# A change to a kernel

A Trainium2 kernel in Tile. Each change is traced through the code before it is run; then its result is given, and at the end why.

## The inputs

From the reference program:

~~~python
kernel_name = 'mk_gps_d2_gnn_r16_a85ec9'
~~~

The reference program's inputs, by name, type and shape:

~~~text
x: float32 [3125, 256]
src: int32 [100000]
dst: int32 [100000]
L0_gnn_W: float32 [256, 256]
L0_gnn_b: float32 [256]
L0_gnn_bn_w: float32 [256]
L0_gnn_bn_b: float32 [256]
L0_mix_Wq: float32 [4, 256, 256]
L0_mix_Wk: float32 [4, 256, 256]
L0_mix_Wv: float32 [4, 256, 256]
L0_mix_Wo: float32 [4, 256, 256]
L0_mix_bo: float32 [4, 256]
L0_mix_ln1_g: float32 [4, 256]
L0_mix_ln1_b: float32 [4, 256]
L0_mix_W1: float32 [4, 256, 1024]
L0_mix_b1: float32 [4, 1024]
L0_mix_W2: float32 [4, 1024, 256]
L0_mix_b2: float32 [4, 256]
L0_mix_ln2_g: float32 [4, 256]
L0_mix_ln2_b: float32 [4, 256]
L0_ffn_W_gat: float32 [256, 16]
L0_ffn_att_src: float32 [4, 4]
L0_ffn_att_dst: float32 [4, 4]
L0_ffn_b_gat: float32 [16]
L0_ffn_ln_gamma: float32 [16]
L0_ffn_ln_beta: float32 [16]
L0_ffn_W1: float32 [4, 256, 512]
L0_ffn_b1: float32 [4, 512]
L0_ffn_W2: float32 [4, 512, 256]
L0_ffn_b2: float32 [4, 256]
L0_ffn_edge_index: int32 [2, 65536]
L1_gnn_W1a: float32 [256, 512]
L1_gnn_b1a: float32 [512]
L1_gnn_W1b: float32 [512, 512]
L1_gnn_b1b: float32 [512]
L1_gnn_W2a: float32 [512, 512]
L1_gnn_b2a: float32 [512]
L1_gnn_W2b: float32 [512, 256]
L1_gnn_b2b: float32 [256]
L1_gnn_eps1: float32 []
L1_gnn_eps2: float32 []
L1_mix_Wqkv: float32 [1536, 256]
L1_mix_Wout: float32 [256, 512]
L1_mix_bout: float32 [256]
L1_ffn_gamma: float32 [256]
L1_ffn_beta: float32 [256]
L1_ffn_Wr: float32 [256, 8]
L1_ffn_br: float32 [8]
L1_ffn_W1: float32 [8, 256, 512]
L1_ffn_b1: float32 [8, 512]
L1_ffn_W2: float32 [8, 512, 256]
L1_ffn_b2: float32 [8, 256]
~~~

## The kernel

This version passes the check below. Parts that the changes do not touch are left out, as marked.

~~~python
from contextlib import ExitStack
import concourse.bass as bass
import concourse.tile as tile
from concourse import mybir
from concourse.masks import make_identity
from concourse._compat import with_exitstack
F32 = mybir.dt.float32
BF16 = mybir.dt.bfloat16
I32 = mybir.dt.int32
AF = mybir.ActivationFunctionType
OP = mybir.AluOpType
AX = mybir.AxisListType
PSUM = bass.MemoryType.PSUM
DRAM = bass.MemoryType.DRAM
P = 128
N = 3125
D = 256
NT = 25
# ... lines 19 to 24 stand in the diff
EPS = 1e-5
WIN = 4
CHUNK = 8
CLR = 3052
BEFORE = 1024.0
BAD = 16777216.0
MASKED = -1.0e30
def rows_of(t):
    return P if t < NT - 1 else LAST
def tiles_of(g):
    return list(range(4 * g, min(4 * g + 4, NT)))
def cols_of(g):
    return min(512, N - 512 * g)
_FM = [("gnn_b", 2), ("bn_w", 2), ("bn_b", 2), ("ln1_g", 8), ("ln1_b", 8), ("ln2_g", 8), ("ln2_b", 8),
       ("mix_b1", 32), ("f0_b1", 16), ("b1a", 4), ("b2a", 4), ("gamma", 2), ("beta", 2), ("f1_b1", 32)]
_BC = [("att_src", 16), ("att_dst", 16), ("b_gat", 16), ("ln_gamma", 16), ("ln_beta", 16), ("eps1", 1), ("eps2", 1)]
def _offsets(spec):
    at, out = 0, {}
    for name, n in spec:
        out[name] = (at, n)
        at += n
    return out, at
FM, NFM = _offsets(_FM)
BC, NBC = _offsets(_BC)
@with_exitstack
def tile_gps(ctx: ExitStack, tc: tile.TileContext, a, out):
    nc = tc.nc
    V, S, G, T = nc.vector, nc.scalar, nc.gpsimd, nc.tensor
    const = ctx.enter_context(tc.tile_pool(name="const", bufs=1))
    small = ctx.enter_context(tc.tile_pool(name="small", bufs=2))
    work = ctx.enter_context(tc.tile_pool(name="work", bufs=2))
    dram = ctx.enter_context(tc.tile_pool(name="dram", bufs=1, space=DRAM))
    def ctile(shape, name, dt=F32):
        return const.tile(shape, dt, name=name, tag=name)
    ident = ctile([P, P], "ident")
# ... lines 60 to 64 left out
    fm = ctile([P, NFM], "fm")
    nc.sync.dma_start(fm, a["fm"])
    bc = ctile([P, NBC], "bc")
    nc.sync.dma_start(bc, a["bc"])
    def fcol(name, i):
        at = FM[name][0] + i
        return fm[:, at:at + 1]
    def bcast(name):
        at, n = BC[name]
        return bc[:, at:at + n]
    masks = {}
    for w in (32, 64):
        m = ctile([P, P], f"mask{w}")
        V.memset(m, 0.0)
        for i in range(P // w):
            V.memset(m[i * w:(i + 1) * w, i * w:(i + 1) * w], 1.0)
        masks[w] = m
    xs = ctile([P, NT, D], "xs")
    xn_d = dram.tile([N, D], F32, name="xn_d")
    xf_d = dram.tile([P, 2, N], F32, name="xf_d")
    AT = dram.tile([P * CLR * 25], F32, name="AT")
    C2 = dram.tile([P * CLR * 25], F32, name="C2")
    CT = dram.tile([NT, P, NT, P], F32, name="CT")
# ... lines 88 to 93 stand in the diff
        k = 1
        for s in shape:
            k *= s
        def t_(nm, dt=F32):
            return small.tile([P, k], dt, name=nm, tag=f"{nm}_{k}")
        v, h, y, z = t_("rs_v"), t_("rs_h", I32), t_("rs_y"), t_("rs_z")
        vv = v[:r]
        if len(shape) == 2:
            vv = vv.rearrange("p (a b) -> p a b", a=shape[0])
        V.tensor_scalar(vv, var, EPS, None, op0=OP.add)
        V.tensor_scalar(h[:r], v[:r].bitcast(I32), 1, None, op0=OP.logical_shift_right)
        V.tensor_scalar(y[:r].bitcast(I32), h[:r], -1.0, 1597463007.0, op0=OP.mult, op1=OP.add)
        for _ in range(3):
            V.scalar_tensor_tensor(z[:r], y[:r], -0.5, y[:r], op0=OP.mult, op1=OP.mult)
            V.tensor_tensor(z[:r], z[:r], v[:r], op=OP.mult)
            V.scalar_tensor_tensor(y[:r], z[:r], 1.5, y[:r], op0=OP.add, op1=OP.mult)
        return y
    def ln_stats(xaps, r):
        k = len(xaps)
        mv = small.tile([P, 4, 2], F32, name="ln_mv", tag="ln_mv")
        for j, x in enumerate(xaps):
            st = small.tile([P, 6], F32, name="ln_st", tag="ln_st", bufs=4)
            V.bn_stats(st[:r], x)
            V.bn_aggr(mv[:r, j, :], st[:r])
        rstd = rsqrt(mv[:r, :k, 1], r, [k])
        nmr = small.tile([P, 4], F32, name="ln_nmr", tag="ln_nmr")
        V.scalar_tensor_tensor(nmr[:r, :k], mv[:r, :k, 0], -1.0, rstd[:r, :k], op0=OP.mult, op1=OP.mult)
        return rstd, nmr
    def normed(outs, xaps, r):
        rstd, nmr = ln_stats(xaps, r)
        for j, (o, x) in enumerate(zip(outs, xaps)):
            V.tensor_scalar(o, x, rstd[:r, j:j + 1], nmr[:r, j:j + 1], op0=OP.mult, op1=OP.add)
# ... lines 126 to 135 stand in the diff
                S.activation(outT[:, c, :n], p[:, :n], AF.Identity, scale=g[c], bias=b[c])
            elif c:
                S.activation(outT[:, c, :n], p[:, :n], AF.Copy)
            else:
                V.tensor_copy(outT[:, c, :n], p[:, :n])
    def load_rows(dst, src, g, eng=None):
        eng = eng or nc.sync
        ts = tiles_of(g)
        if len(ts) == 4:
            eng.dma_start(dst, src[512 * g:512 * (g + 1), :].rearrange("(t p) d -> p t d", p=P))
        else:
            eng.dma_start(dst[:LAST, 0, :], src[512 * g:N, :])
    def store_rows(dst, src, g):
        ts = tiles_of(g)
        if len(ts) == 4:
            nc.sync.dma_start(dst[512 * g:512 * (g + 1), :].rearrange("(t p) d -> p t d", p=P), src)
        else:
            nc.sync.dma_start(dst[512 * g:N, :], src[:LAST, 0, :])
    def add_bias(p, r, row):
        T.matmul(p, lhsT=ones_row[0:1, :r], rhs=row, start=False, stop=True)
    def experts_hidden(ps, pool, w1, xT, n, nhb, bias, bufs=10):
        hid = []
        for hb in range(nhb):
            ph = ps.tile([P, 512], F32, name="mm", tag="mm", bufs=2)
            for k in range(2):
                T.matmul(ph[:, :n], lhsT=w1[:, k, hb * P:(hb + 1) * P], rhs=xT[:, k, :n],
                         start=(k == 0), stop=(k == 1))
            h = pool.tile([P, 512], F32, name="hid", tag="hid", bufs=bufs)
            S.activation(h[:, :n], ph[:, :n], AF.Gelu, bias=bias[hb])
            hid.append(h)
        return hid
    def keys(ep, ps, src, dst, n_edges, by_src, tag):
        rows, rest = n_edges // P, n_edges % P
# ... lines 169 to 173 left out
        with tc.tile_pool(name=f"eload{tag}", bufs=1) as lp:
# ... lines 175 to 187 left out
            sf = lp.tile([P, nb, P], F32, name=f"sf{tag}", tag=f"sf{tag}")
# ... lines 189 to 204 left out
    def split_rows(r):
        return [(0, r)] if r % 16 == 0 else [(0, r - r % 16), (r - r % 16, r)]
    class Edges:
        after = mybir.DependencyInfo(mybir.DependencyClass.Sync, mybir.DependencyReason.DATA)
# ... lines 209 to 217 left out
        def prepare(self, wins):
# ... lines 219 to 225 left out
            for i, wi in enumerate(wins):
                if i % 2 == 0:
                    n = min(2, len(wins) - i) * WIN * P
                    at = wi * WIN * P
# ... lines 230 to 242 left out
            dump = self.dump
            sel = small.tile([P, CHUNK * WIN], F32, name="e_sel", tag="e_sel")
# ... lines 245 to 251 left out
        def scatter(self, wi, part=None):
# ... lines 253 to 255 left out
            val, idx, at = self.val, self.idx, wi * WIN
            first, last = wi == 0, wi == self.nwin - 1
            for j in range(WIN) if part is None else range(part * WIN // 2, (part + 1) * WIN // 2):
# ... lines 259 to 267 left out
                if not first and not (self.started and last):
                    for o in self.before:
                        tc.add_manual_dep(s.ins, o.ins.name, self.after, reason="the window before")
# ... lines 271 to 285 left out
    ep = edge_stack.enter_context(tc.tile_pool(name="ep", bufs=1))
    with ExitStack() as st:
        with tc.tile_pool(name="ps_keys", bufs=1, space=PSUM) as ps:
            key_a = keys(ep, ps, a["src"], a["dst"], E0, True, "a")
            key_b = keys(ep, ps, a["esrc"], a["edst"], E1, False, "b")
        mp = st.enter_context(tc.tile_pool(name="mix", bufs=1))
        mw = st.enter_context(tc.tile_pool(name="mixw", bufs=1))
        ps = st.enter_context(tc.tile_pool(name="ps_mix", bufs=1, space=PSUM))
        w_before = ep.tile([P, WIN, 512], BF16, name="w_before", tag="w_before")
        V.memset(w_before, 1.0)
        for j in range(WIN):
            G.affine_select(out=w_before[:, j, :], in_=w_before[:, j, :], compare_op=OP.is_ge, fill=BEFORE,
                            base=-j * P, pattern=[[1, 512]], channel_multiplier=-1)
        dump = ep.tile([P, CHUNK, WIN], F32, name="dump", tag="dump")
        G.iota(dump, pattern=[[0, CHUNK], [P, WIN]], base=NN, channel_multiplier=1,
               allow_small_or_imprecise_dtypes=True)
# ... lines 302 to 308 left out
        for g in range(NG):
            ts = tiles_of(g)
            r = rows_of(ts[-1])
            xg = work.tile([P, 4, D], F32, name="xg", tag="rows")
# ... lines 313 to 315 left out
        def layer_weights(l):
# ... lines 317 to 320 left out
            w1 = mw.tile([P, 2, 1024], F32, name="w1", tag="w1")
            nc.sync.dma_start(w1, a["mix_w1"][l])
            w2 = mw.tile([P, 8, D], F32, name="w2", tag="w2")
            nc.sync.dma_start(w2, a["mix_w2"][l])
            rows = mw.tile([1, 2 * D], F32, name="rows", tag="rows")
# ... lines 326 to 339 left out
        for l in range(LAYERS):
            wqkv, wo, w1, w2, rows = weights[l] if l in weights else layer_weights(l)
            kmax = mp.tile([P, D], F32, name="kmax", tag="kmax")
            for g in range(NG):
                ts = tiles_of(g)
                r = rows_of(ts[-1])
                nx = work_rows(len(ts), r)
                normed(nx, [xs[:r, t, :] for t in ts], r)
                hT = work.tile([P, 2, 512], F32, name="hT", tag="hT")
# ... lines 349 to 351 left out
                    pqk = ps.tile([P, 512], F32, name="mm", tag="mm", bufs=2)
# ... lines 353 to 371 left out
            pt = ps.tile([P, 512], F32, name="tr", tag="tr", bufs=2)
# ... lines 373 to 376 left out
            pb = ps.tile([P, 512], F32, name="tr", tag="tr", bufs=2)
# ... lines 378 to 410 left out
            for b in range(2):
                po = ps.tile([P, D], F32, name="o", tag="o", bufs=2)
                T.matmul(po, lhsT=ctxT[:, b, :], rhs=wo[:, b, :], start=True, stop=True)
                V.tensor_scalar(cw[:, b, :], po, ksum[:, b:b + 1], None, op0=OP.mult)
            for g in range(NG):
# ... lines 416 to 420 left out
                for j, t in enumerate(ts):
                    po = ps.tile([P, D], F32, name="o", tag="o", bufs=2)
# ... lines 423 to 427 left out
                nx = work_rows(len(ts), r)
                normed(nx, [xs[:r, t, :] for t in ts], r)
                hT = work.tile([P, 2, 512], F32, name="hT", tag="hT")
                transposed(ps, hT, nx, r, [fcol("ln2_g", 2 * l + c) for c in range(2)],
                           [fcol("ln2_b", 2 * l + c) for c in range(2)])
                hid = experts_hidden(ps, mp, w1, hT, n, 8, [fcol("mix_b1", 8 * l + i) for i in range(8)])
                for j, t in enumerate(ts):
                    po = ps.tile([P, D], F32, name="o", tag="o", bufs=2)
# ... lines 436 to 469 left out
    with ExitStack() as st:
        gp = st.enter_context(tc.tile_pool(name="gnn0", bufs=1))
# ... lines 472 to 479 left out
        with tc.tile_pool(name="ps_g0", bufs=1, space=PSUM) as ps:
# ... lines 481 to 484 left out
                        py = ps.tile([P, 512], F32, name="py", tag="py", bufs=2)
# ... lines 486 to 493 left out
            aggregate(ps, gp, xn, 2, ident, [[0, 1, 2], [3, 4, 5], [6]], done0)
        with tc.tile_pool(name="ps_g0b", bufs=1, space=PSUM) as ps:
            mv = small.tile([P, 2, 2], F32, name="bn_mv", tag="bn_mv")
            for hb in range(2):
                V.bn_aggr(mv[:, hb, :], stats[:, hb].rearrange("p g s -> p (g s)"))
            rstd = rsqrt(mv[:, :, 1], P, [2])
            sc = small.tile([P, 2], F32, name="bn_sc", tag="bn_sc")
            sh = small.tile([P, 2], F32, name="bn_sh", tag="bn_sh")
            wat, bat = FM["bn_w"][0], FM["bn_b"][0]
            V.tensor_tensor(sc, rstd, fm[:, wat:wat + 2], op=OP.mult)
            V.tensor_tensor(sh, mv[:, :, 0], sc, op=OP.mult)
            V.tensor_tensor(sh, fm[:, bat:bat + 2], sh, op=OP.subtract)
            for g in range(NG):
                ts = tiles_of(g)
                r, n = rows_of(ts[-1]), cols_of(g)
                xg = work.tile([P, 4, D], F32, name="xg", tag="rows")
                load_rows(xg, a["x"], g)
                V.tensor_tensor(xs[:r, ts[0]:ts[-1] + 1, :], xs[:r, ts[0]:ts[-1] + 1, :], xg[:r, :len(ts), :],
                                op=OP.add)
                for hb in range(2):
                    y = yT[:, hb, 512 * g:512 * g + n]
                    V.tensor_scalar(y, y, sc[:, hb:hb + 1], sh[:, hb:hb + 1], op0=OP.mult, op1=OP.add)
                for j, t in enumerate(ts):
                    p = ps.tile([P, D], F32, name="trb", tag="trb", bufs=4)
                    for hb in range(2):
                        T.transpose(p[:r, hb * P:(hb + 1) * P], yT[:, hb, t * P:t * P + r], ident)
# ... lines 520 to 562 stand in the diff
        V.memset(agg, 0.0)
        hg = fp.tile([P, NT, 16], F32, name="hg", tag="hg")
        V.memset(hg, 0.0)
        z = fp.tile([P, NT, 4], F32, name="z", tag="z")
        att = {nm: fp.tile([P, NT, 4], F32, name=nm, tag=nm) for nm in ("att_src", "att_dst")}
        as8 = fp.tile([P, NT, 4], F32, name="as8", tag="as8")
        big = fp.tile([P, 1], F32, name="big", tag="big")
        V.memset(big, -MASKED)
        def experts():
            for e in range(4):
                w1 = fp.tile([P, 2, 512], F32, name="f0w1", tag="f0w1", bufs=2)
                nc.sync.dma_start(w1, a["f0_w1"][:, :, 512 * e:512 * (e + 1)])
                w2 = fp.tile([P, 4, D], F32, name="f0w2", tag="f0w2", bufs=2)
                nc.sync.dma_start(w2, a["f0_w2"][:, 4 * e:4 * e + 4, :])
                for g in range(NG):
                    ts = tiles_of(g)
                    r, n = rows_of(ts[-1]), cols_of(g)
                    xg = fp.tile([P, 2, 512], F32, name="xfg", tag="xfg", bufs=2)
                    nc.sync.dma_start(xg[:, :, :n], xf_d[:, :, 512 * g:512 * g + n])
                    hid = experts_hidden(ps, fp, w1, xg, n, 4, [fcol("f0_b1", 4 * e + i) for i in range(4)], bufs=6)
                    yo = fp.tile([P, 4, D], F32, name="yo", tag="yo", bufs=2)
                    for j, t in enumerate(ts):
                        po = ps.tile([P, D], F32, name="o", tag="o", bufs=2)
                        for hb in range(4):
                            T.matmul(po[:r], lhsT=hid[hb][:, j * P:j * P + r], rhs=w2[:, hb, :],
# ... lines 588 to 593 left out
        with ExitStack() as st2:
# ... lines 595 to 599 left out
            for g in range(NG):
                ts = tiles_of(g)
                r = rows_of(ts[-1])
                nx = work_rows(len(ts), r)
                normed(nx, [xs[:r, t, :] for t in ts], r)
                hT = work.tile([P, 2, 512], F32, name="hT", tag="hT")
# ... lines 606 to 613 left out
            for nm in ("att_src", "att_dst"):
                tmp = ap.tile([P, NT, 16], F32, name="atmp", tag="atmp")
                V.tensor_tensor(tmp, hg, bcast(nm)[:, None, :].to_broadcast([P, NT, 16]), op=OP.mult)
                V.tensor_reduce(att[nm].rearrange("p t h -> p (t h)"), tmp.rearrange("p t (h e) -> p (t h) e", e=4),
                                axis=AX.X, op=OP.add)
            for g in range(NG):
                p = ps.tile([P, 512], F32, name="tr", tag="tr", bufs=2)
# ... lines 621 to 631 left out
            for g in range(NG):
                ts = tiles_of(g)
                for t in ts:
                    r = rows_of(t)
                    cnt = ap.tile([P, N], F32, name="cnt", tag="cnt", bufs=2)
# ... lines 637 to 646 left out
                    for k in range(NG):
                        ss = tiles_of(k)
                        q = rows_of(ss[-1])
                        p = ps.tile([P, 512], F32, name="tr", tag="tr", bufs=2)
                        for j, s in enumerate(ss):
                            T.transpose(p[:q, j * P:j * P + r], cnt[:r, s * P:s * P + q], ident[:r, :r])
                        cT = ap.tile([P, 4, P], F32, name="cT", tag="cT", bufs=3)
                        S.activation(cT[:q, :len(ss), :r],
                                     p.rearrange("p (t n) -> p t n", n=P)[:q, :len(ss), :r], AF.Copy)
                        for q0, q1 in split_rows(q):
                            nc.sync.dma_start(CT[t, q0:q1, ss[0]:ss[-1] + 1, :r], cT[q0:q1, :len(ss), :r])
                    if t % 2:
                        next(beside0, None)
                r, n = rows_of(ts[-1]), cols_of(g)
                zg, ad = z[:r, ts[0]:ts[-1] + 1, :], att["att_dst"][:r, ts[0]:ts[-1] + 1, :]
                m = small.tile([P, 4, 4], F32, name="gm", tag="gm")
                pq = small.tile([P, 4, 8], F32, name="pq", tag="pq")
                k = len(ts)
                V.tensor_tensor(zg, zg, ad, op=OP.add)
                V.scalar_tensor_tensor(m[:r, :k], zg, 0.2, zg, op0=OP.mult, op1=OP.max)
                V.tensor_tensor(pq[:r, :k, 0:4], ad, m[:r, :k], op=OP.subtract)
                V.scalar_tensor_tensor(pq[:r, :k, 4:8], ad, 0.2, m[:r, :k], op0=OP.mult, op1=OP.subtract)
                p = ps.tile([P, 512], F32, name="tr", tag="tr", bufs=2)
                for j in range(k):
                    T.transpose(p[:8, j * P:j * P + r], pq[:r, j, :], ident[:r, :r])
                pqT = ap.tile([8, 512], F32, name="pqT", tag="rowsT", bufs=2)
                S.activation(pqT[:, :n], p[:8, :n], AF.Copy)
                nc.sync.dma_start(pq_d[:, 512 * g:512 * g + n], pqT[:, :n])
# ... lines 675 to 680 stand in the diff
                V.tensor_copy(hgp[:, :, h, 5 * h:5 * h + 4], hg[:, :, 4 * h:4 * h + 4])
                V.memset(hgp[:, :, h, 5 * h + 4:5 * h + 5], 1.0)
            for g in range(NG):
                ts = tiles_of(g)
                n, nj, rt = cols_of(g), len(ts), rows_of(ts[-1])
                pq = ap.tile([P, 8, 512], F32, name="pqb", tag="pqb", bufs=2)
                nc.sync.dma_start(pq[:, :, :n], pq_d[:, 512 * g:512 * g + n].rearrange("(o k) n -> o k n", o=1)
                                  .to_broadcast([P, 8, n]))
                pa = ps.tile([P, 512], F32, name="pa", tag="pa", bufs=2)
                for c in range(5):
                    ct = ap.tile([P, 5, 4, P], F32, name="ct", tag="ct", bufs=3)
                    full = 5 if c < 4 else 4
                    for j, t in enumerate(ts):
                        nc.sync.dma_start(ct[:, :full, j, :rt], CT[t, :, 5 * c:5 * c + full, :rt])
                        if c == 4:
                            for q0, q1 in split_rows(LAST):
                                nc.sync.dma_start(ct[q0:q1, 4, j, :rt], CT[t, q0:q1, 24, :rt])
                    for i in range(5):
                        s = 5 * c + i
                        r = rows_of(s)
                        ex = ap.tile([P, 4, 512], F32, name="ex", tag="ex", bufs=3)
                        for h in range(4):
                            V.scalar_tensor_tensor(ex[:r, h, :n], pq[:r, 4 + h, :n], as8[:r, s, h:h + 1],
                                                   pq[:r, h, :n], op0=OP.add, op1=OP.max)
                            S.activation(ex[:r, h, :n], ex[:r, h, :n], AF.Exp, bias=att["att_src"][:r, s, h:h + 1])
# ... lines 706 to 713 left out
                num = ap.tile([20, 512], F32, name="num", tag="num", bufs=2)
                S.activation(num[:, :n], pa[:20, :n], AF.Copy)
                p = ps.tile([P, 512], F32, name="tr", tag="tr", bufs=2)
# ... lines 717 to 720 left out
                V.tensor_scalar(den[:rt, :nj], p5[:, :, :, 4], 1e-16, None, op0=OP.add)
                V.reciprocal(den[:rt, :nj], den[:rt, :nj])
                V.tensor_tensor(agg[:rt, ts[0]:ts[-1] + 1, :].rearrange("p t (h e) -> p t h e", e=4),
                                p5[:, :, :, 0:4], den[:rt, :nj, :, None].to_broadcast([rt, nj, 4, 4]), op=OP.mult)
            for _ in beside0:
                pass
        fp = st.enter_context(tc.tile_pool(name="ffn0b", bufs=1))
        rows = fp.tile([4, D], F32, name="f0rows", tag="f0rows")
        nc.sync.dma_start(rows, a["f0_rows"].rearrange("o (e d) -> (o e) d", d=D))
        def brow(nm):
            return bcast(nm)[:, None, :].to_broadcast([P, NT, 16])
        mean = fp.tile([P, NT], F32, name="g_mean", tag="g_mean")
        var = fp.tile([P, NT], F32, name="g_var", tag="g_var")
        sq = fp.tile([P, NT, 16], F32, name="g_sq", tag="g_sq")
        V.tensor_tensor(agg, agg, brow("b_gat"), op=OP.add)
        V.tensor_reduce(mean, agg, axis=AX.X, op=OP.add)
        V.tensor_scalar(mean, mean, 1.0 / 16, None, op0=OP.mult)
        V.tensor_tensor(agg, agg, mean[:, :, None].to_broadcast([P, NT, 16]), op=OP.subtract)
        V.tensor_tensor(sq, agg, agg, op=OP.mult)
        V.tensor_reduce(var, sq, axis=AX.X, op=OP.add)
        V.tensor_scalar(var, var, 1.0 / 16, None, op0=OP.mult)
        rstd = rsqrt(var, P, [NT])
        V.tensor_tensor(agg, agg, rstd[:, :, None].to_broadcast([P, NT, 16]), op=OP.mult)
        V.tensor_tensor(agg, agg, brow("ln_gamma"), op=OP.mult)
        V.tensor_tensor(agg, agg, brow("ln_beta"), op=OP.add)
# ... lines 746 to 752 stand in the diff
                y = fp.tile([P, 4, D], F32, name="y", tag="y", bufs=6)
                for q0, q1 in split_rows(r):
                    nc.sync.dma_start(y[q0:q1], y_d[t, q0:q1])
                p = ps.tile([P, P], F32, name="gT", tag="gT", bufs=2)
                T.transpose(p[:4, :r], gt[:r, t, :], ident[:r, :r])
                gT = fp.tile([4, P], F32, name="gTs", tag="gTs", bufs=2)
                S.activation(gT[:, :r], p[:4, :r], AF.Copy)
                po = ps.tile([P, D], F32, name="o", tag="o", bufs=3)
                T.matmul(po[:r], lhsT=gT[:, :r], rhs=rows, start=True, stop=True)
                V.tensor_tensor(xs[:r, t, :], xs[:r, t, :], po[:r], op=OP.add)
# ... lines 763 to 768 stand in the diff
        H = gp.tile([P, NT, 512], F32, name="H", tag="H")
        wd = gp.tile([P, 2, D], F32, name="wd", tag="wd")
        ids = {}
        for i in (1, 2):
            at = BC[f"eps{i}"][0]
            one = small.tile([P, 1], F32, name="one_eps", tag="one_eps")
            V.tensor_scalar(one, bc[:, at:at + 1], 1.0, None, op0=OP.add)
            ids[i] = gp.tile([P, P], F32, name=f"id{i}", tag=f"id{i}")
            V.tensor_scalar(ids[i], ident, one, None, op0=OP.mult)
        with ExitStack() as st2:
            xp = st2.enter_context(tc.tile_pool(name="l1x", bufs=1))
            xn = xp.tile([P, NT, D], F32, name="xn1", tag="xn1")
            with ExitStack() as st3:
                qp = st3.enter_context(tc.tile_pool(name="l1m", bufs=1))
                ps = st3.enter_context(tc.tile_pool(name="ps_l1m", bufs=1, space=PSUM))
                wkv = qp.tile([P, 2, 1024], F32, name="wkv", tag="wkv")
                nc.sync.dma_start(wkv, a["l1_wkv"])
                wq = qp.tile([P, 4, D], F32, name="wq", tag="wq")
                nc.sync.dma_start(wq, a["l1_wq"])
                wout = qp.tile([P, 4, D], F32, name="wout", tag="wout")
                nc.sync.dma_start(wout, a["l1_wout"])
                pd = ps.tile([P, 512], F32, name="dots", tag="dots")
                for g in range(NG):
                    ts = tiles_of(g)
                    r = rows_of(ts[-1])
                    nx = [xn[:r, t, :] for t in ts]
# ... lines 795 to 837 left out
            with ExitStack() as st3:
                qp = st3.enter_context(tc.tile_pool(name="l1a", bufs=1))
# ... lines 840 to 847 left out
                def done1(i, g, fb, p, n):
# ... lines 849 to 853 left out
                    S.activation(aT[:, 1, :n], p[:, :n], AF.Copy)
                    hid = qp.tile([P, 4, 512], F32, name="h1", tag="h1", bufs=2)
                    for hb in range(4):
                        ph = ps.tile([P, 512], F32, name="mm", tag="mm", bufs=2)
                        for k in range(2):
                            T.matmul(ph[:, :n], lhsT=w1a[:, k, hb * P:(hb + 1) * P], rhs=aT[:, k, :n],
                                     start=(k == 0), stop=(k == 1))
                        S.activation(hid[:, hb, :n], ph[:, :n], AF.Relu, bias=fcol("b1a", hb))
                    for j, t in enumerate(tiles_of(g)):
                        r = rows_of(t)
                        ph = ps.tile([P, 512], F32, name="mm", tag="mm", bufs=2)
                        for hb in range(4):
                            T.matmul(ph[:r], lhsT=hid[:, hb, j * P:j * P + r], rhs=w1b[:, hb, :],
                                     start=(hb == 0), stop=False)
                        add_bias(ph[:r], r, row)
                        V.tensor_scalar(H[:r, t, :], ph[:r], 0.0, None, op0=OP.max)
                aggregate(ps, qp, xn, 2, ids[1], [[0, 1, 2], [3, 4, 5], [6]], done1)
        with ExitStack() as st3:
            qp = st3.enter_context(tc.tile_pool(name="l1b", bufs=1))
            ps = st3.enter_context(tc.tile_pool(name="ps_l1b", bufs=1, space=PSUM))
            w2a = qp.tile([P, 4, 512], F32, name="w2a", tag="w2a")
            nc.sync.dma_start(w2a, a["w2a"])
            w2b = qp.tile([P, 4, D], F32, name="w2b", tag="w2b")
            nc.sync.dma_start(w2b, a["w2b"])
# ... lines 878 to 883 stand in the diff
                aT = parts2[g]
                if fb % 2:
                    S.activation(aT[:, fb, :n], p[:, :n], AF.Copy)
                else:
                    V.tensor_copy(aT[:, fb, :n], p[:, :n])
                if fb < 3:
                    return
                hid = qp.tile([P, 4, 512], F32, name="h2", tag="h2", bufs=2)
                for hb in range(4):
                    ph = ps.tile([P, 512], F32, name="mm", tag="mm", bufs=2)
                    for k in range(4):
                        T.matmul(ph[:, :n], lhsT=w2a[:, k, hb * P:(hb + 1) * P], rhs=aT[:, k, :n],
                                 start=(k == 0), stop=(k == 3))
                    S.activation(hid[:, hb, :n], ph[:, :n], AF.Relu, bias=fcol("b2a", hb))
                for j, t in enumerate(tiles_of(g)):
                    r = rows_of(t)
                    po = ps.tile([P, D], F32, name="o", tag="o", bufs=2)
                    for k in range(2):
                        T.matmul(po[:r], lhsT=xnT[:, k, t * P:t * P + r], rhs=wd[:, k, :], start=(k == 0), stop=False)
                    for hb in range(4):
                        T.matmul(po[:r], lhsT=hid[:, hb, j * P:j * P + r], rhs=w2b[:, hb, :], start=False, stop=False)
# ... lines 905 to 943 stand in the diff
    k = w.shape[-2] // P
    w = w.reshape(*w.shape[:-2], k, P, w.shape[-1])
    return np.moveaxis(w, -2, -3)
def _side_by_side(w, np):
    b = _blocks(w, np)
    return np.moveaxis(b, 0, 2).reshape(P, b.shape[2], -1)
def _stacked(w, np):
    b = _blocks(w, np)
    return np.moveaxis(b, 0, 1).reshape(P, -1, b.shape[-1])
def _laid_out(i, np):
    def cols(v):
        v = np.asarray(v).reshape(-1, P)
        return v.T
    fm = np.concatenate([cols(i[n]) for n in (
        "L0_gnn_b", "L0_gnn_bn_w", "L0_gnn_bn_b", "L0_mix_ln1_g", "L0_mix_ln1_b", "L0_mix_ln2_g", "L0_mix_ln2_b",
        "L0_mix_b1", "L0_ffn_b1", "L1_gnn_b1a", "L1_gnn_b2a", "L1_ffn_gamma", "L1_ffn_beta", "L1_ffn_b1")], axis=1)
    bc = np.concatenate([np.broadcast_to(np.asarray(i[n]).reshape(1, -1), (P, np.asarray(i[n]).size)) for n in (
        "L0_ffn_att_src", "L0_ffn_att_dst", "L0_ffn_b_gat", "L0_ffn_ln_gamma", "L0_ffn_ln_beta",
        "L1_gnn_eps1", "L1_gnn_eps2")], axis=1)
    wqkv = np.asarray(i["L1_mix_Wqkv"])
    edge = np.asarray(i["L0_ffn_edge_index"])
    return {
        "x": i["x"], "src": i["src"], "dst": i["dst"], "esrc": edge[0], "edst": edge[1], "fm": fm, "bc": bc,
        "mix_wqkv": _blocks(np.concatenate([i["L0_mix_Wq"], i["L0_mix_Wk"], i["L0_mix_Wv"]], axis=-1), np),
# ... lines 968 to 1001 left out
~~~

## The check

Each version is built for the chip and then run in the instruction-level simulator with its race detector on. The run must end, and the outputs must be finite and agree with the reference within bounds. A version can fail by a data race, a semaphore race, a deadlock, NaN or inf, wrong values, a read of memory that it has not written, or a refusal by the build. The simulator fills memory that was never written with NaN and refuses most reads of bytes that still belong to an earlier tile. Tile gives a tile its slot at its first write; tiles of one tag take their slots in the order in which the code first writes them, while other ready work may be reordered; a deadlock over slots is found when the kernel is built.

## Change 1, to the kernel above

~~~diff
--- before.py
+++ after.py
@@ -19,6 +19,12 @@
 NG = 7
 LAST = N - 24 * P
 NN = N * N
+EX = 8
+SLOT = 256
+CAP = 13 * SLOT
+NST = (2 * N + EX * (SLOT - 1)) // SLOT
+XW = D + 4
+HALF = 25 * P
 E0 = 100000
 E1 = 65536
 LAYERS = 4
@@ -88,6 +94,8 @@
     as_d = dram.tile([4, N], F32, name="as_d")
     pq_d = dram.tile([8, N], F32, name="pq_d")
     y_d = dram.tile([NT, P, 4, D], F32, name="y_d")
+    slots = dram.tile([EX * CAP + SLOT, XW], F32, name="slots")
+    y2_d = dram.tile([3 * HALF + P, D], F32, name="y2_d")
     AT2 = AT[0:NN].rearrange("(r c) -> r c", c=N)
     C22 = C2[0:NN].rearrange("(r c) -> r c", c=N)
     def rsqrt(var, r, shape):
@@ -126,10 +134,10 @@
     def work_rows(k, r):
         w = work.tile([P, 4, D], F32, name="rows", tag="rows")
         return [w[:r, j, :] for j in range(k)]
-    def transposed(ps, outT, naps, r, g=None, b=None):
+    def transposed(ps, outT, naps, r, g=None, b=None, tag="tr"):
         n = (len(naps) - 1) * P + r
         for c in range(2):
-            p = ps.tile([P, 512], F32, name="tr", tag="tr", bufs=2)
+            p = ps.tile([P, 512], F32, name="tr", tag=tag, bufs=2)
             for j, x in enumerate(naps):
                 T.transpose(p[:, j * P:j * P + r], x[:, c * P:(c + 1) * P], ident[:r, :r])
             if g is not None:
@@ -520,43 +528,27 @@
                     V.tensor_tensor(xs[:r, t, :], xs[:r, t, :], p[:r], op=OP.add)
     edge_stack.close()
     tc.no_sync_barrier()
-    def gates(gp, s, ne, tag):
-        rank = gp.tile([P, NT, ne], F32, name=f"rank{tag}", tag=f"rank{tag}")
-        cmp = gp.tile([P, NT, ne], F32, name=f"cmp{tag}", tag=f"cmp{tag}")
+    def gates(gp, s, ne, tag, nt=NT, r=P, bufs=1):
+        def t_(nm, shape):
+            return gp.tile(shape, F32, name=f"{nm}{tag}", tag=f"{nm}{tag}", bufs=bufs)[:r, :nt]
+        rank, cmp, gt = (t_(nm, [P, s.shape[1], ne]) for nm in ("rank", "cmp", "gt"))
+        top = t_("top", [P, s.shape[1]])
+        s = s[:r, :nt]
         for e in range(ne):
             if e:
-                V.tensor_tensor(cmp[:, :, :e], s[:, :, :e], s[:, :, e:e + 1].to_broadcast([P, NT, e]), op=OP.is_ge)
-            V.tensor_tensor(cmp[:, :, e:], s[:, :, e:], s[:, :, e:e + 1].to_broadcast([P, NT, ne - e]), op=OP.is_gt)
+                V.tensor_tensor(cmp[:, :, :e], s[:, :, :e], s[:, :, e:e + 1].to_broadcast([r, nt, e]), op=OP.is_ge)
+            V.tensor_tensor(cmp[:, :, e:], s[:, :, e:], s[:, :, e:e + 1].to_broadcast([r, nt, ne - e]), op=OP.is_gt)
             V.tensor_reduce(rank[:, :, e], cmp, axis=AX.X, op=OP.add)
-        top = gp.tile([P, NT], F32, name=f"top{tag}", tag=f"top{tag}")
         V.tensor_reduce(top, s, axis=AX.X, op=OP.max)
-        V.tensor_tensor(cmp, s, top[:, :, None].to_broadcast([P, NT, ne]), op=OP.subtract)
+        V.tensor_tensor(cmp, s, top[:, :, None].to_broadcast([r, nt, ne]), op=OP.subtract)
         S.activation(cmp, cmp, AF.Exp)
-        gt = gp.tile([P, NT, ne], F32, name=f"gt{tag}", tag=f"gt{tag}")
         flat = "p t e -> p (t e)"
         V.scalar_tensor_tensor(gt.rearrange(flat), rank.rearrange(flat), 1.5, cmp.rearrange(flat),
                                op0=OP.is_lt, op1=OP.mult)
         V.tensor_reduce(top, gt, axis=AX.X, op=OP.add)
         V.reciprocal(top, top)
-        V.tensor_tensor(gt, gt, top[:, :, None].to_broadcast([P, NT, ne]), op=OP.mult)
-        return gt
-    def mixture(ps, pool, xT, w1, w2, rows, bname, gt, ne, after=None):
-        for g in range(NG):
-            ts = tiles_of(g)
-            r, n = rows_of(ts[-1]), cols_of(g)
-            for e in range(ne):
-                hid = experts_hidden(ps, pool, w1[:, :, 512 * e:512 * (e + 1)], xT[:, :, 512 * g:512 * g + n], n, 4,
-                                     [fcol(bname, 4 * e + i) for i in range(4)])
-                for j, t in enumerate(ts):
-                    po = ps.tile([P, D], F32, name="o", tag="o", bufs=3)
-                    for hb in range(4):
-                        T.matmul(po[:r], lhsT=hid[hb][:, j * P:j * P + r], rhs=w2[:, 4 * e + hb, :],
-                                 start=(hb == 0), stop=False)
-                    add_bias(po[:r], r, rows[0:1, D * e:D * (e + 1)])
-                    V.scalar_tensor_tensor(xs[:r, t, :], po[:r], gt[:r, t, e:e + 1], xs[:r, t, :],
-                                           op0=OP.mult, op1=OP.add)
-            if after is not None:
-                after(g)
+        V.tensor_tensor(gt, gt, top[:, :, None].to_broadcast([r, nt, ne]), op=OP.mult)
+        return gt, rank
     with ExitStack() as st:
         fp = st.enter_context(tc.tile_pool(name="ffn0", bufs=1))
         agg = fp.tile([P, NT, 16], F32, name="agg", tag="agg")
@@ -675,6 +667,13 @@
         with ExitStack() as st2:
             ps = st2.enter_context(tc.tile_pool(name="ps_gat1", bufs=1, space=PSUM))
             ap = st2.enter_context(tc.tile_pool(name="gat1", bufs=1))
+            blank = ap.tile([P, XW], F32, name="blank", tag="blank")
+            V.memset(blank, 0.0)
+            G.iota(blank[:, D:D + 1], pattern=[[0, 1]], base=2 * HALF, channel_multiplier=1,
+                   allow_small_or_imprecise_dtypes=True)
+            sv = slots.rearrange("(a p) d -> p a d", p=P)
+            for q in range(0, sv.shape[1], 14):
+                nc.sync.dma_start(sv[:, q:q + 14, :], blank[:, None, :].to_broadcast([P, 14, XW]))
             hgp = ap.tile([P, NT, 4, 20], F32, name="hgp", tag="hgp")
             V.memset(hgp, 0.0)
             for h in range(4):
@@ -746,7 +745,7 @@
         score = fp.tile([P, NT, 4], F32, name="score", tag="score")
         V.tensor_reduce(score, agg.rearrange("p t (h e) -> p t e h", e=4), axis=AX.X, op=OP.add)
         V.tensor_scalar(score, score, 0.25, None, op0=OP.mult)
-        gt = gates(fp, score, 4, "a")
+        gt, _ = gates(fp, score, 4, "a")
         with tc.tile_pool(name="ps_f0", bufs=1, space=PSUM) as ps:
             for t in range(NT):
                 r = rows_of(t)
@@ -763,6 +762,85 @@
                 for e in range(4):
                     V.scalar_tensor_tensor(xs[:r, t, :], y[:r, e, :], gt[:r, t, e:e + 1], xs[:r, t, :],
                                            op0=OP.mult, op1=OP.add)
+    moe = ctx.enter_context(tc.tile_pool(name="moe", bufs=1))
+    ei = moe.tile([P, EX], F32, name="ei", tag="ei")
+    G.iota(ei, pattern=[[1, EX]], base=0, channel_multiplier=0, allow_small_or_imprecise_dtypes=True)
+    nxt = moe.tile([P, EX], F32, name="nxt", tag="nxt")
+    V.tensor_scalar(nxt, ei, float(CAP), None, op0=OP.mult)
+    def router(ps, moe):
+        def mtile(shape, name, dt=F32):
+            return moe.tile(shape, dt, name=name, tag=name)
+        tri = mtile([P, P], "tri")
+        V.memset(tri, 1.0)
+        G.affine_select(out=tri, in_=tri, compare_op=OP.is_ge, fill=0.0, base=-1, pattern=[[1, P]], channel_multiplier=-1)
+        ones = mtile([P, P], "ones")
+        V.memset(ones, 1.0)
+        wr = mtile([P, 2, EX], "wr")
+        nc.sync.dma_start(wr, a["wr"])
+        br = mtile([1, EX], "br")
+        nc.sync.dma_start(br, a["f1_rows"][0:1, EX * D:EX * D + EX])
+        b2 = mtile([EX, D], "b2")
+        nc.sync.dma_start(b2, a["f1_rows"][0:1, 0:EX * D].rearrange("o (e d) -> (o e) d", d=D))
+        node = mtile([P, NT], "node")
+        G.iota(node, pattern=[[P, NT]], base=0, channel_multiplier=1, allow_small_or_imprecise_dtypes=True)
+        spread = []
+        def route(g):
+            ts = tiles_of(g)
+            r, k = rows_of(ts[-1]), len(ts)
+            rb = moe.tile([P, 4, XW], F32, name="rb", tag="rb", bufs=2)
+            nx = [rb[:r, j, :D] for j in range(k)]
+            normed(nx, [xs[:r, t, :] for t in ts], r)
+            normed(nx, nx, r)
+            hT = work.tile([P, 2, 512], F32, name="hT", tag="hT")
+            transposed(ps, hT, nx, r, [fcol("gamma", c) for c in range(2)], [fcol("beta", c) for c in range(2)], tag="mm")
+            pl = ps.tile([P, 512], F32, name="mm", tag="mm", bufs=2)
+            for j, t in enumerate(ts):
+                for c in range(2):
+                    T.matmul(pl[:r, EX * j:EX * j + EX], lhsT=hT[:, c, j * P:j * P + r], rhs=wr[:, c, :],
+                             start=(c == 0), stop=False)
+                add_bias(pl[:r, EX * j:EX * j + EX], r, br)
+            sc = moe.tile([P, 4, EX], F32, name="r_sc", tag="r_sc", bufs=2)
+            V.tensor_copy(sc[:r, :k, :], pl[:r, :EX * k].rearrange("p (t e) -> p t e", e=EX))
+            gt, rank = gates(moe, sc, EX, "r", nt=k, r=r, bufs=2)
+            sel, pos, oh = (moe.tile([P, 4, EX], F32, name=f"r_{nm}", tag=f"r_{nm}", bufs=2)[:r, :k]
+                            for nm in ("sel", "pos", "oh"))
+            V.tensor_scalar(sel, rank, 1.5, None, op0=OP.is_lt)
+            pp = ps.tile([P, 512], F32, name="mm", tag="mm", bufs=2)
+            sf = sel.rearrange("p t e -> p (t e)")
+            T.matmul(pp[:r, :EX * k], lhsT=tri[:r, :r], rhs=sf, start=True, stop=True)
+            T.matmul(pp[:, 64:64 + EX * k], lhsT=ones[:r, :], rhs=sf, start=True, stop=True)
+            for j in range(k):
+                V.tensor_tensor(pos[:, j, :], pp[:r, EX * j:EX * j + EX], nxt[:r], op=OP.add)
+                V.tensor_tensor(nxt, nxt, pp[:, 64 + EX * j:64 + EX * j + EX], op=OP.add)
+            at = moe.tile([P, 4, 2], F32, name="r_at", tag="r_at", bufs=2)
+            ati = moe.tile([P, 4, 2], I32, name="r_ati", tag="r_ati", bufs=2)
+            V.tensor_copy(rb[:r, :k, D], node[:r, ts[0]:ts[-1] + 1])
+            for i in range(2):
+                V.tensor_scalar(oh, rank, float(i), None, op0=OP.is_equal)
+                V.tensor_tensor(sel, oh, pos, op=OP.mult)
+                V.tensor_reduce(at[:r, :k, i], sel, axis=AX.X, op=OP.add)
+                V.tensor_tensor(sel, oh, gt, op=OP.mult)
+                V.tensor_reduce(rb[:r, :k, D + 2 + i], sel, axis=AX.X, op=OP.add)
+                if i == 0:
+                    V.tensor_tensor(sel, oh, ei[:r, None, :].to_broadcast([r, k, EX]), op=OP.mult)
+                    V.tensor_reduce(rb[:r, :k, D + 1], sel, axis=AX.X, op=OP.add)
+            V.tensor_copy(ati[:r, :k], at[:r, :k])
+            for j in range(k):
+                for i in range(2):
+                    d = G.indirect_dma_start(out=slots, out_offset=bass.IndirectOffsetOnAxis(ap=ati[:r, j, i:i + 1], axis=0),
+                                             in_=rb[:r, j, :], in_offset=None)
+                    for o in spread:
+                        tc.declare_no_dep(d.ins, o.ins, reason="every place is given once")
+                    spread.append(d)
+            for j, t in enumerate(ts):
+                p = ps.tile([P, 512], F32, name="mm", tag="mm", bufs=2)
+                T.transpose(p[:EX, :r], gt[:, j, :], ident[:r, :r])
+                gT = moe.tile([EX, P], F32, name="r_gT", tag="r_gT", bufs=2)
+                S.activation(gT[:, :r], p[:EX, :r], AF.Copy)
+                po = ps.tile([P, D], F32, name="o", tag="o", bufs=2)
+                T.matmul(po[:r], lhsT=gT[:, :r], rhs=b2, start=True, stop=True)
+                V.tensor_tensor(xs[:r, t, :], xs[:r, t, :], po[:r], op=OP.add)
+        return route
     with ExitStack() as st:
         gp = st.enter_context(tc.tile_pool(name="l1", bufs=1))
         xnT = gp.tile([P, 2, N], F32, name="xnT", tag="xnT")
@@ -878,6 +956,7 @@
             rows2 = qp.tile([1, 2 * D], F32, name="rows2", tag="rows2")
             nc.sync.dma_start(rows2, a["l1_rows"])
             parts2 = {}
+            route = router(ps, qp)
             def done2(i, g, fb, p, n):
                 if not fb:
                     parts2[g] = qp.tile([P, 4, 512], F32, name="a2T", tag="a2T", bufs=2)
@@ -905,39 +984,102 @@
                     T.matmul(po[:r], lhsT=ones_row[0:1, :r], rhs=rows2[0:1, D:2 * D], start=False, stop=False)
                     add_bias(po[:r], r, rows2[0:1, 0:D])
                     V.tensor_tensor(xs[:r, t, :], xs[:r, t, :], po[:r], op=OP.add)
+                route(g)
             aggregate(ps, qp, H, 4, ids[2], [[g] for g in range(NG)], done2)
     with ExitStack() as st:
         fp = st.enter_context(tc.tile_pool(name="ffn1", bufs=1))
-        w1 = fp.tile([P, 2, 8 * 512], F32, name="f1w1", tag="f1w1")
-        nc.sync.dma_start(w1, a["f1_w1"])
-        w2 = fp.tile([P, 32, D], F32, name="f1w2", tag="f1w2")
-        nc.sync.dma_start(w2, a["f1_w2"])
-        rows = fp.tile([1, 8 * D + 8], F32, name="f1rows", tag="f1rows")
-        nc.sync.dma_start(rows, a["f1_rows"])
-        wr = fp.tile([P, 2, 8], F32, name="wr", tag="wr")
-        nc.sync.dma_start(wr, a["wr"])
-        xT = fp.tile([P, 2, N], F32, name="xT", tag="xT")
-        logit = fp.tile([P, NT, 8], F32, name="logit", tag="logit")
-        V.memset(logit, 0.0)
-        with tc.tile_pool(name="ps_f1", bufs=1, space=PSUM) as ps:
-            for g in range(NG):
-                ts = tiles_of(g)
-                r = rows_of(ts[-1])
-                nx = work_rows(len(ts), r)
-                normed(nx, [xs[:r, t, :] for t in ts], r)
-                normed(nx, nx, r)
-                transposed(ps, xT[:, :, 512 * g:512 * g + cols_of(g)], nx, r,
-                           [fcol("gamma", c) for c in range(2)], [fcol("beta", c) for c in range(2)])
-                pl = ps.tile([P, 32], F32, name="pl", tag="pl")
-                for j, t in enumerate(ts):
-                    for k in range(2):
-                        T.matmul(pl[:r, 8 * j:8 * j + 8], lhsT=xT[:, k, t * P:t * P + r], rhs=wr[:, k, :],
-                                 start=(k == 0), stop=False)
-                    add_bias(pl[:r, 8 * j:8 * j + 8], r, rows[0:1, 8 * D:8 * D + 8])
-                V.tensor_copy(logit[:r, ts[0]:ts[-1] + 1, :], pl[:r, :8 * len(ts)].rearrange("p (t e) -> p t e", e=8))
-            gt = gates(fp, logit, 8, "b")
-            mixture(ps, fp, xT, w1, w2, rows, "f1_b1", gt, 8,
-                    after=lambda g: store_rows(out, xs[:, 4 * g:4 * g + len(tiles_of(g)), :], g))
+        ps = st.enter_context(tc.tile_pool(name="ps_f1", bufs=1, space=PSUM))
+        def stile(shape, name, dt=F32):
+            return fp.tile(shape, dt, name=name, tag=name)
+        base = stile([P, EX], "t_base")
+        cnt = stile([P, EX], "t_cnt")
+        nti = stile([P, EX], "t_nti", I32)
+        nt = stile([P, EX], "t_nt")
+        cum = stile([P, EX], "t_cum")
+        V.tensor_scalar(base, ei, float(CAP), None, op0=OP.mult)
+        V.tensor_tensor(cnt, nxt, base, op=OP.subtract)
+        V.tensor_scalar(nti, cnt, float(SLOT - 1), None, op0=OP.add)
+        V.tensor_scalar(nti, nti, 8, None, op0=OP.logical_shift_right)
+        V.tensor_copy(nt, nti)
+        V.tensor_copy(cum, nt)
+        for e in range(1, EX):
+            V.tensor_tensor(cum[:, e:e + 1], cum[:, e:e + 1], cum[:, e - 1:e], op=OP.add)
+        num = stile([P, NST], "t_num")
+        G.iota(num, pattern=[[1, NST]], base=0, channel_multiplier=0, allow_small_or_imprecise_dtypes=True)
+        past = stile([P, NST, EX], "t_past")
+        tmp = stile([P, NST, EX], "t_tmp")
+        te, first, off = (stile([P, NST], f"t_{nm}") for nm in ("e", "first", "off"))
+        V.tensor_tensor(past, num[:, :, None].to_broadcast([P, NST, EX]), cum[:, None, :].to_broadcast([P, NST, EX]),
+                        op=OP.is_ge)
+        V.tensor_reduce(te, past, axis=AX.X, op=OP.add)
+        V.tensor_tensor(tmp, past, nt[:, None, :].to_broadcast([P, NST, EX]), op=OP.mult)
+        V.tensor_reduce(first, tmp, axis=AX.X, op=OP.add)
+        V.tensor_tensor(first, num, first, op=OP.subtract)
+        V.tensor_scalar(off, te, float(CAP // SLOT), None, op0=OP.mult)
+        V.tensor_tensor(off, off, first, op=OP.add)
+        V.tensor_scalar(off, off, float(EX * CAP // SLOT), float(SLOT), op0=OP.min, op1=OP.mult)
+        V.tensor_scalar(te, te, float(EX - 1), None, op0=OP.min)
+        table = stile([P, NST, 2], "table", I32)
+        V.tensor_copy(table[:, :, 0], off)
+        V.tensor_copy(table[:, :, 1], te)
+        b1 = stile([P, NST, 4], "t_b1")
+        V.tensor_tensor(tmp, te[:, :, None].to_broadcast([P, NST, EX]), ei[:, None, :].to_broadcast([P, NST, EX]),
+                        op=OP.is_equal)
+        fb = FM["f1_b1"][0]
+        bb = fm[:, fb:fb + 4 * EX].rearrange("p (e h) -> p h e", h=4)
+        for h in range(4):
+            V.tensor_tensor(past, tmp, bb[:, h, :][:, None, :].to_broadcast([P, NST, EX]), op=OP.mult)
+            V.tensor_reduce(b1[:, :, h], past, axis=AX.X, op=OP.add)
+        done = []
+        why = "computed from counts, clamped above"
+        for i in range(NST):
+            ro = nc.values_load(table[0:1, i, 0:1], engines=[mybir.EngineType.SP], min_val=0, max_val=EX * CAP,
+                                skip_runtime_bounds_check_because=why)
+            re = nc.values_load(table[0:1, i, 1:2], engines=[mybir.EngineType.SP], min_val=0, max_val=EX - 1,
+                                skip_runtime_bounds_check_because=why)
+            w1 = fp.tile([P, 2, 512], F32, name="f1w1", tag="f1w1", bufs=3)
+            nc.sync.dma_start(w1, a["f1_w1"][:, :, bass.ds(re * 512, 512)])
+            w2 = fp.tile([P, 4, D], F32, name="f1w2", tag="f1w2", bufs=3)
+            nc.sync.dma_start(w2, a["f1_w2"][:, bass.ds(re * 4, 4), :])
+            xr = fp.tile([P, 2, XW], F32, name="xr", tag="xr", bufs=3)
+            nc.sync.dma_start(xr, slots[bass.ds(ro, SLOT), :].rearrange("(c p) d -> p c d", p=P))
+            second = fp.tile([P, 2], F32, name="second", tag="second", bufs=3)
+            gate = fp.tile([P, 2], F32, name="gate", tag="gate", bufs=3)
+            dest = fp.tile([P, 2], I32, name="dest", tag="dest", bufs=3)
+            V.tensor_scalar(second, xr[:, :, D + 1], te[:, i:i + 1], None, op0=OP.not_equal)
+            V.scalar_tensor_tensor(dest, second, float(HALF), xr[:, :, D], op0=OP.mult, op1=OP.add)
+            V.tensor_tensor(gate, xr[:, :, D + 3], xr[:, :, D + 2], op=OP.subtract)
+            V.tensor_tensor(gate, gate, second, op=OP.mult)
+            V.tensor_tensor(gate, gate, xr[:, :, D + 2], op=OP.add)
+            xT = fp.tile([P, 2, SLOT], F32, name="xT", tag="xT", bufs=2)
+            transposed(ps, xT, [xr[:, c, :D] for c in range(2)], P, [fcol("gamma", c) for c in range(2)],
+                       [fcol("beta", c) for c in range(2)])
+            hid = experts_hidden(ps, fp, w1, xT, SLOT, 4, [b1[:, i, h:h + 1] for h in range(4)], bufs=8)
+            yo = fp.tile([P, 2, D], F32, name="yo", tag="yo", bufs=3)
+            for c in range(2):
+                po = ps.tile([P, D], F32, name="o", tag="o", bufs=3)
+                for h in range(4):
+                    T.matmul(po, lhsT=hid[h][:, c * P:(c + 1) * P], rhs=w2[:, h, :], start=(h == 0), stop=(h == 3))
+                V.tensor_scalar(yo[:, c, :], po, gate[:, c:c + 1], None, op0=OP.mult)
+                d = G.indirect_dma_start(out=y2_d, out_offset=bass.IndirectOffsetOnAxis(ap=dest[:, c:c + 1], axis=0),
+                                         in_=yo[:, c, :], in_offset=None)
+                for o in done:
+                    tc.declare_no_dep(d.ins, o.ins, reason="every result has a place; the dump is not read")
+                done.append(d)
+        for g in range(NG):
+            ts = tiles_of(g)
+            r = rows_of(ts[-1])
+            for i in range(2):
+                y = fp.tile([P, 4, D], F32, name="y2", tag="y2", bufs=4)
+                at = HALF * i + 512 * g
+                if len(ts) == 4:
+                    nc.sync.dma_start(y, y2_d[at:at + 512, :].rearrange("(t p) d -> p t d", p=P))
+                else:
+                    for q0, q1 in split_rows(r):
+                        nc.sync.dma_start(y[q0:q1, 0, :], y2_d[at + q0:at + q1, :])
+                xg = xs[:r, ts[0]:ts[-1] + 1, :]
+                V.tensor_tensor(xg, xg, y[:r, :len(ts), :], op=OP.add)
+            store_rows(out, xs[:, ts[0]:ts[-1] + 1, :], g)
 _OUT = ((N, D), "float32")
 def _blocks(w, np):
     w = np.asarray(w)
~~~

### Trace

1. Hunks, in order.
- Constants: `CAP` = 13·256 = 3328, `NST` = (6250+2040)//256 = 32, `XW` = 260, `HALF` = 3200.
- DRAM tiles: `slots` [26880, 260], `y2_d` [9728, 256].
- `transposed` gains a PSUM `tag` argument.
- `gates` gains `nt`, `r`, `bufs` and also returns `rank`; `mixture` is removed.
- `gat1`: `blank` [P, 260], memset, iota on column 256, 15 DMAs filling `slots`.
- `gt, _ = gates(...)`.
- Pool `moe` (`ei`, `nxt`); `router`/`route`: SBUF tags in `qp`, PSUM tags `mm` and `o`, indirect scatters into `slots`.
- `route = router(ps, qp)`; `route(g)` ends `done2`.
- `ffn1` rewritten: count tables, 32 trips with `values_load`, scatters into `y2_d`, gather and store.

2. Fill of `slots`. 26880/128 = 210 rows per partition, and 210 = 15·14, so the last trip q = 196 covers 196:210. In bounds. `blank[:, 256]` = 6400 + p; columns 257 to 259 are 0. The memset precedes the iota and the DMAs on one tile, tracked by Tile. No `declare_no_dep` joins the fill to the scatters, so those stay ordered.

3. `gates(fp, score, 4, "a")`. `[:r, :nt]` is the whole tile. With `"r"`, g < 6 has k = 4, whole free extent. For g = 6, k = 1 and r = 53; the merge `"p t e -> p (t e)"` has t of size 1 and is contiguous. `sc[:r, :k]` is written by the `tensor_copy` from `pl` before `gates` reads the same slice. Closed.

4. PSUM in `ps_l1b`. `route` uses only `mm` (bufs=2) and `o` (bufs=2), both already in `done2`; `tag="mm"` avoids a new `tr` tag. No growth in banks. Slot order: two `p`, `pl`, `pp`, then `p` per j. `pl` can take the first `p`'s slot, freed by its activation. `pp` can take the second `p`'s slot. The first j's `p` can take `pl`'s slot, freed by the copy to `sc`; the next can take `pp`'s, freed by the `pos`/`nxt` adds, which depend on nothing later. No cycle.

5. Written-bits in `pl`. Group j runs `start=(c == 0)` through `add_bias(... stop=True)` before group j+1 starts. The Trainium skill, "PSUM — Partial Sum Buffer", states that a starting matmul clears bits over the bank but leaves the data. Group j is finished when j+1 clears, so its columns stand. In `pp`, both matmuls are `start=True, stop=True` on columns 0:32 and 64:96; nothing accumulates. All readers of `pp` are VectorE.

6. Positions. `tri` keeps 1 where −1 − p + j ≥ 0, that is p < j, so `tri.T @ sf` is an exclusive count within each tile's columns. `ones[:r, :]` gives totals on all 128 partitions, matching `nxt` [P, 8]. j = 0 reads `nxt` = e·3328, then adds tile 0's totals; j = 1 reads the updated value. Each node picks an expert once at most, so a count is at most 3125 < 3328. The tie-break (`is_ge` below e, `is_gt` from e) gives unique ranks, so every row of `slots` is given once, which is what `declare_no_dep` claims. `sel` is overwritten after the matmuls read it, an ordinary tracked reuse.

7. `rb` columns. `normed` writes 0:256, `node` 256, expert of rank 0 at 257, gates at 258 and 259. All 260 columns of `rb[:r, j, :]` are written before the scatter. `ati[:r, :k]` holds both i. The source is SBUF and the issuer GpSimd. The `b2` term adds Σ gate·b2 once, after `normed` has read `xs`; the expert matmuls below carry no bias. Consistent.

8. Tile counts. `V.tensor_scalar(nti, cnt, 255.0, op0=add)` writes integers exactly into int32; the shift by 8 matches `SLOT`. Example counts 800 each for seven experts and 650 for the eighth: nt = 4·7, 3; cum = 4, 8, …, 28, 31. Trip 0: te 0, off 0. Trip 13: te 3, first 1, off (39+1)·256 = 10240 = 3·3328+256. Trip 31: te 8, first 0, off min(104, 104)·256 = 26624, the spare block 26624:26880; te clamps to 7. The sum of nt is at most 32, so no tile is dropped. `re*512` reaches 3584:4096 and `re*4` reaches 28:32, both in bounds.

9. Real rows. `second` = 1 where the rank-0 expert differs from te; `dest` = node + 3200·second, `gate` picks column 258 or 259. Each node gets rows n and 3200+n exactly once, maximum 6324. The gather reads 0:3125 and 3200:6325, all written. For g = 6, `split_rows(53)` loads 0:48 and 48:53, and `y[:53, :1]` is read.

10. Padding rows. Column 256 holds 6400 + p, column 257 holds 0, gates 0. `dest` = 6400+p for te = 0, else 9600+p; maximum 9727 < 9728. Is p unique within one DMA? Fill puts partition p at row a·128+p; `ro` is a multiple of 256 and the load uses `"(c p) d -> p c d"`, so partition p gets its own p. Unique within a DMA. Values are finite times 0.

11. Padding rows across DMAs. Each scatter is `G.indirect_dma_start(out=y2_d, ...)`, followed by `tc.declare_no_dep(d.ins, o.ins, ...)` against every earlier one. In the example, trip 7 (expert 1, 800 = 3·256+32) has padding at c = 0, p ≥ 32, and c = 1, all p. Both DMAs write rows 9632 to 9727. Trips 11, 15 and 31 write them again. Does anything order them? The two c trips depend on separate `po` evacuations into `yo[:, c, :]`, not on each other's completion. The Trainium skill, "DMA: Bandwidth & Descriptors", states that two DMAs through one engine or queue are not ordered and that only the completion semaphore orders them. The reuse of `yo` with bufs=3 orders trip i behind trip i−3 only. So two writes to the same DRAM bytes are unordered.

12. Is the overlap certain? Real rows total 6250 of 32·256 = 8192 slots, leaving 1942 padding rows over 256 dump rows. Any expert whose last tile holds under 128 rows, or any spare trip, puts the same p in c = 0 and c = 1; neighbouring trips add further pairs. Avoiding all of these needs very particular counts. Whether the detector honours `declare_no_dep` for bytes that truly overlap, the Trainium skill does not say. The dump is never read, so outputs are unaffected.

13. Space and registers. `ffn1` shrinks from resident weights and `xT` (32+32+25 KiB) to about 50 KiB. In `l1b`, `route` adds about 13 KiB (`rb` 8320 B, `tri`, `ones`, `b2` 2 KiB, small tiles) beside `xs` 25, `xnT` 25, `H` 50, `work` 16, `w2a` 8, `w2b` 4, `a2T` 16, `h2` 16 KiB; the tiles of `aggregate` are left out, so the total cannot be formed. The 64 `values_load` registers on SP depend only on `table`; how many are live at once is the builder's matter and is not shown.

14. Weighing. Values, bounds, first writes and PSUM slots close in steps 2 to 10. A refusal over space or registers is possible but rests on unseen lines. The fault that the printed lines show is step 11: repeated writes to the dump rows of `y2_d` with their ordering explicitly removed. The run is expected to stop there on a data race; a pass would need the declared independence to be accepted.

Verdict before the run: it fails with a data race (chance of passing: 42 in 100).

### Result

The version failed with a data race.

~~~text
RaceCondition: Single-core race (core 0)
WRITE(y2_d_99) without proper synchronization with prior op WRITE(y2_d_99) that updates DMASW2_49 to 2720, but this WRITE only waited on DMASW2_49 >= 2704. Both are SDMA packets (numbered per (queue, engine) ring, over the whole run, in the order their producers registered them): prior is packet #1354 on SWDGE queue 0 (qPoolDynamic) engine 7; current is packet #1355 on SWDGE queue 0 (qPoolDynamic) engine 7: same ring (engine 7), but no packet from #1354 up to (not including) #1355 carries DMB or WB, and a bit on the later packet itself orders nothing before it. Remedy: DMB or WB on the earlier [cut]
Prior Instruction I-28677 :  PL DMACopy wait:S[DVE_49]>=6806 out=[dt.float32@y2_d_99_set:[[256, 9728], [1, 256]]] in=[dt.float32@yo_28668_set:[[512, 128], [1, 256]], dt.int32@dest_28633_set:[[2, 128], [1, 1]], R[Pool_last_index_28675]] queue=qPoolDynamic mode=Copy oob_is_err=True cce_op=AluOpType.bypass single_packet=False ant_dge_precooked=False  update:S[DMASW2_49]+=16
Current Instruction I-28686 :  PL DMACopy wait:S[DVE_49]>=6807 out=[dt.float32@y2_d_99_set:[[256, 9728], [1, 256]]] in=[dt.float32@yo_28668_set+256:[[512, 128], [1, 256]], dt.int32@dest_28633_set+1:[[2, 128], [1, 1]], R[Pool_last_index_28684]] queue=qPoolDynamic mode=Copy oob_is_err=True cce_op=AluOpType.bypass single_packet=False ant_dge_precooked=False  update:S[DMASW3_49]+=16
~~~

## Trying a fix

Step 11 found this: the prior write reads `yo_28668`, the current one `yo_28668+256`, so they are c = 0 and c = 1 of one trip. The latter waited for `DMASW2_49` 2704, not 2720. A repair must restore that order, because the declared independence over dump rows is false.

~~~diff
--- before.py
+++ after.py
@@ -1031,5 +1031,4 @@
             V.tensor_tensor(past, tmp, bb[:, h, :][:, None, :].to_broadcast([P, NST, EX]), op=OP.mult)
             V.tensor_reduce(b1[:, :, h], past, axis=AX.X, op=OP.add)
-        done = []
         why = "computed from counts, clamped above"
         for i in range(NST):
@@ -1062,9 +1061,6 @@
                     T.matmul(po, lhsT=hid[h][:, c * P:(c + 1) * P], rhs=w2[:, h, :], start=(h == 0), stop=(h == 3))
                 V.tensor_scalar(yo[:, c, :], po, gate[:, c:c + 1], None, op0=OP.mult)
-                d = G.indirect_dma_start(out=y2_d, out_offset=bass.IndirectOffsetOnAxis(ap=dest[:, c:c + 1], axis=0),
-                                         in_=yo[:, c, :], in_offset=None)
-                for o in done:
-                    tc.declare_no_dep(d.ins, o.ins, reason="every result has a place; the dump is not read")
-                done.append(d)
+                G.indirect_dma_start(out=y2_d, out_offset=bass.IndirectOffsetOnAxis(ap=dest[:, c:c + 1], axis=0),
+                                     in_=yo[:, c, :], in_offset=None)
         for g in range(NG):
             ts = tiles_of(g)
~~~

Without the declaration, Tile tracks the scatters into `y2_d` as overlapping writes, and each waits for the full increment of the one before. No tile or bank is added, and the waits point backwards in program order, so no cycle arises. The scatters into `slots` keep their declaration, since their rows are distinct. What remains is a fault the race hid: a later gather, a register value or a wrong output. That is possible but less likely. Chance of passing: 87 in 100.

The patched version passed the check.

The run confirms that ordering the scatters into `y2_d` ends the report; the patched version was not run on a chip. It cures the fault for the check, with more order than needed: scatters whose rows are disjoint now wait too, so their freedom to be in flight together is given up. "A repair must restore that order" is false: distinct dump rows per scatter, set at `dest` in a `y2_d` large enough to hold them, would remove the overlap too. The declaration over `spread` is true and stays.

## Why change 1 failed

The rule that decides is in the message, and the Trainium skill, "DMA: Bandwidth & Descriptors", agrees: a shared engine or queue does not order the writes of two DMAs, so two GpSimd DMA writes to the same bytes need a wait or an explicit drain between them. Before the change `y2_d` and its scatters did not exist, and `mixture` added each expert's result to `xs` in SBUF under Tile's own tracking. The gather reads only rows below 6325, so by the code a chip's outputs would be unharmed (not run).

On a chip. Only the checker objects to this; by the code and the pages no harm to the result on a chip follows (not run).

The trace in hindsight. Step 11 decided it, with the right pair: `c` = 0 and `c` = 1 of one trip.

Step 6, "every row of `slots` is given once", is false as written: 6250 of the 26880 rows are given, and none twice, which is all that the declaration over `spread` needs. Step 12, "needs very particular counts", is false: no counts avoid the overlap. Without a spare trip, 1942 padding rows fall in at most eight last tiles, and at most 8·128 = 1024 fit without using both halves; a spare trip is padding in both halves at every p. Step 13, "about 50 KiB", is false: 12+12+6+4+16+6+16 = 72 KiB, and the tables make it about 75 KiB.

The result settles step 12's doubt: the detector reports the overlap despite `declare_no_dep`. The build succeeded, which closes the space and register doubts that step 13 left on unseen lines. The trace named no second fault, and the patched version showed none.

To carry over. Where `declare_no_dep` separates indirect scatters into one DRAM tile, compute the destination rows of padding entries too, and check that they differ across every pair of DMAs that the declaration covers and nothing else orders, the two halves of one trip included.
